# A change to a kernel

A Trainium2 kernel in raw Bass. Each change is traced through the code before it is run; then its result is given, and at the end why.

## The inputs

From the reference program:

~~~python
kernel_name = 'mk_lm_tower_d2_tok_ids768_r4_0ce7c9'
~~~

The reference program's inputs, by name, type and shape:

~~~text
x: int32 [4, 1024]
L0_tok_weight: float32 [192, 50257]
L0_attn_W_qkv: float32 [12, 16, 48]
L0_attn_b_qkv: float32 [12, 48]
L0_attn_W_out: float32 [192, 192]
L0_attn_b_out: float32 [192]
L0_ffn_router_w: float32 [192, 8]
L0_ffn_router_b: float32 [8]
L0_ffn_w1: float32 [8, 192, 512]
L0_ffn_w2: float32 [8, 192, 512]
L0_ffn_w3: float32 [8, 512, 192]
L1_attn_w_qkv: float32 [576, 192]
L1_attn_b_qkv: float32 [576]
L1_attn_w_proj: float32 [192, 192]
L1_attn_b_proj: float32 [192]
L1_attn_projection: float32 [64, 16]
L1_ffn_w_router: float32 [8, 192]
L1_ffn_expert_bias: float32 [8]
L1_ffn_Wg: float32 [8, 384, 192]
L1_ffn_Wu: float32 [8, 384, 192]
L1_ffn_Wd: float32 [8, 192, 384]
L1_ffn_sg: float32 [384, 192]
L1_ffn_su: float32 [384, 192]
L1_ffn_sd: float32 [192, 384]
~~~

## The kernel

This version passes the check below. Parts that the changes do not touch are left out, as marked.

~~~python
from contextlib import ExitStack, contextmanager
import numpy as np
import concourse.bass as bass
from concourse import mybir
F32 = mybir.dt.float32
BF16 = mybir.dt.bfloat16
I32 = mybir.dt.int32
U32 = mybir.dt.uint32
ALU = mybir.AluOpType
ACT = mybir.ActivationFunctionType
AX = mybir.AxisListType
P = 128
D = 192
DB = D - P
B, S = 4, 1024
T = B * S
NT = T // P
CT = 4
CHUNK = CT * P
TB = S // P
H, HD = 12, 16
GH = 4
NG = H // GH
# ... lines 24 to 36 left out
START = 1
CHUNKS = NT // CT
# ... lines 39 to 45 left out
    def take(self, started, from_zero=()):
        made = [self.nc.alloc_semaphore(n) for n in (*started, *from_zero)]
        self.by_name.update(zip((*started, *from_zero), made))
        self.waiting = made[:len(started)]
        return made
# ... lines 51 to 56 left out
        for sem in self.waiting:
# ... lines 58 to 61 left out
def numbered(names, n):
    return [f"{name}{i}" for name in names.split() for i in range(n)]
class Chain:
    def __init__(self, eng, sem, per_turn=0, turn=0):
        self.eng, self.sem, self.base, self.n, self.per_turn = eng, sem, turn * per_turn, 0, per_turn
    def __call__(self, ins):
        self.n += 1
        ins.then_inc(self.sem, 1)
        self.eng.wait_ge(self.sem, START + self.base + self.n)
def sems(new_sem, names):
    return {n: new_sem(n) for n in names.split()}
def layer_norm_stats(nc, dve, link, tiles, stats, mv, var_eps, var_ready):
    dve.nop(nofuse=True)
    for j, tile in enumerate(tiles):
        last = nc.vector.bn_stats(stats[:, j, :], tile)
    link(last)
    dve.nop(nofuse=True)
    for j in range(len(tiles)):
        last = nc.vector.bn_aggr(mv[:, j, :], stats[:, j, :])
    link(last)
    nc.vector.tensor_scalar(var_eps, mv[:, :, 1], EPS, None, ALU.add).then_inc(var_ready, 1)
def layer_norm_apply(nc, link, tiles, normed, mv, var_eps, std, tmp):
    link(nc.vector.reciprocal(tmp, std))
    link(nc.vector.tensor_tensor(tmp, tmp, var_eps, ALU.mult))
    link(nc.vector.tensor_tensor(tmp, tmp, std, ALU.add))
    link(nc.vector.tensor_scalar(tmp, tmp, 0.5, None, ALU.mult))
    link(nc.vector.reciprocal(tmp, tmp))
    for j, tile in enumerate(tiles):
        last = nc.vector.tensor_scalar(normed[:, j, :], tile, mv[:, j, 0:1], tmp[:, j:j + 1],
                                       ALU.subtract, ALU.mult)
    return last
def pipeline(eng, turns, start, step, finish):
    def turn(i):
        step((1, i), (0, i), (0, i + 1))
        step((0, i + 1), (1, i), (1, i + 1))
    start()
    step((0, 0), None, (1, 0))
    with eng.Fori(0, turns - 1) as i:
        turn(i)
    step((1, turns - 1), (0, turns - 1), None)
    finish()
# ... lines 103 to 107 left out
    main, rest, order = ((s.q_main, s.q_rest, Q_STACK), (s.k_main, s.k_rest, K_STACK))[which]
# ... lines 109 to 114 left out
    for which in range(2):
        for odd in range(2):
            load_stack(eng, s, b, g, which, odd)
def embed_and_project(nc, a, s):
    with ExitStack() as ctx:
        new_sem = s.semaphores
        def sb(name, shape, dt=F32):
            return ctx.enter_context(nc.sbuf_tensor("ep_" + name, shape, dt))
        h, v_nat, ps = s.h, s.v_nat, s.psum
# ... lines 124 to 130 left out
        stats = sb("stats", [P, 2, CT, 6])
        mv = sb("mv", [P, 2, CT, 2])
        var_eps = sb("var_eps", [P, 2, CT])
        std = sb("std", [P, 2, CT])
        tmp = sb("tmp", [P, 2, CT])
# ... lines 136 to 141 left out
        two = {n: [new_sem(f"ep_{n}{u}") for u in range(2)] for n in
               ("var", "std", "xn", "xt_ps", "xt", "v_ps", "high", "middle", "low")}
# ... lines 144 to 146 left out
        PS_XA, PS_XB, PS_QK, PS_V = 0, 1, 2, 5
# ... lines 148 to 199 left out
                layer_norm_stats(nc, dve, link, tiles, stats[:, u], mv[:, u], var_eps[:, u], two["var"][u])
# ... lines 201 to 224 left out
        def _(act):
# ... lines 226 to 248 left out
            def copy_v(c, half):
                k, u = divmod(c, 2)
                act.wait_ge(two["v_ps"][u], START + 2 * k + half + 1)
                first = c * CT + 2 * half
# ... lines 253 to 275 left out
            def transpose(c):
                k, u = divmod(c, 2)
                pe.wait_ge(two["xn"][u], START + k + 1)
                if c:
                    k0, u0 = divmod(c - 1, 2)
                    pe.wait_ge(two["xt"][u0], START + 2 * (k0 + 1))
                for j in range(CT):
                    nc.tensor.transpose(ps[:, PS_XA, j * P:(j + 1) * P], xn[:, u, j, 0:P], s.ident[:])
                    last = nc.tensor.transpose(ps[0:DB, PS_XB, j * P:(j + 1) * P], xn[:, u, j, P:D], s.ident[:])
                last.then_inc(two["xt_ps"][u], 1)
# ... lines 286 to 307 left out
def softmax_attention(nc, a, s):
    with ExitStack() as ctx:
        new_sem = s.semaphores
        def sb(name, shape, dt=F32):
            return ctx.enter_context(nc.sbuf_tensor("sa_" + name, shape, dt))
        ps, v_nat, attn = s.psum, s.v_nat, s.attn
        HALF = 512
        SLOTS = 3
        OUT = 4 + SLOTS
        STEPS = 2 * TB
        W = 32
        IT = HALF // P
        q_main, q_rest, k_main, k_rest, loaded = s.q_main, s.q_rest, s.k_main, s.k_rest, s.loaded
        v_ext = sb("v_ext", [P, NG, TB, GH, W])
        probs = sb("probs", [P, 2, GH, HALF])
# ... lines 323 to 329 stand in the diff
        unread = sb("unread", [P, 2, 2, HALF], BF16)
        count_up = sb("count_up", [P, P], I32)
        max_dram = nc.dram_tensor("max_rows_dram", [NG, GH * TB, P], BF16, kind="Internal").ap()
        def per_group(name):
            return [new_sem(f"sa_{name}{g}") for g in range(NG)]
        max_stored, max_loaded, v_ready = map(per_group, ("max_stored", "max_loaded", "v_ready"))
        scores_done, exp_done, pv_done, max_done = map(per_group, ("scores_done", "exp_done", "pv_done", "max_done"))
        ring_full = [new_sem(f"sa_ring_full{r}") for r in range(SLOTS)]
        ring_free = [new_sem(f"sa_ring_free{r}") for r in range(SLOTS)]
        out_copied = [new_sem(f"sa_out_copied{r}") for r in range(2)]
        inv_done, out_done, v_init, ones_row, constants = (
            new_sem("sa_" + n) for n in ("inv_done", "out_done", "v_init", "ones_row", "constants"))
        negated, lowest, differences, plain, relus, joined, rows_turned, rows_taken = (new_sem("sa_" + n) for n in (
# ... lines 343 to 345 left out
        GROUPS = B * NG
        UNITS = GH * TB * 2
        PER = UNITS // STEPS
        AHEAD = 6
# ... lines 350 to 353 left out
        PAIRS = GH // 2 * TB
        ROWS = PAIRS + 2
        before = pairs_of(0, 0, PAIRS) + pairs_of(1, 0, 2) + ["rows"] + pairs_of(1, 2, AHEAD)
        joins = [i for i in range(len(before)) if i != ROWS]
        RING0 = 0
        def split_units(n, st):
            if st < STEPS - AHEAD:
                return max_units(n + 1, (AHEAD + st) * PER, (AHEAD + st + 1) * PER) if n + 1 < GROUPS else []
            k = st - (STEPS - AHEAD)
            return max_units(n + 2, k * PER, (k + 1) * PER) if n + 2 < GROUPS else []
        def tail_units(n, st):
            tail = []
            if st == 1 and n > 0:
                tail.append(("out", n - 1, 1))
# ... lines 368 to 379 stand in the diff
        def taken(unit):
# ... lines 381 to 387 stand in the diff
                row = odd * DB + MAX_ROW
                sp.dma_start(q_rest[row:row + 1, g, :, :], rows[odd]).then_inc(max_loaded[g], 16)
        @block.sync
        def _(sp):
            for g in range(1, NG):
                load_stacks(sp, s, 0, g)
# ... lines 394 to 405 stand in the diff
                    for u in range(2):
                        sp.wait_ge(s.parts_sent[u], START + 4 * 16 * (b + 2))
                    load_stacks(sp, s, b + 1, g)
        @block.gpsimd
        def _(pool):
# ... lines 411 to 413 left out
            nc.gpsimd.memset(v_ext[:, :, :, :, HD:HD + 1], 1.0).then_inc(v_init, 1)
# ... lines 415 to 440 left out
            def divide(n, half):
                b, g = divmod(n, NG)
                pool.wait_ge(inv_done, START + 2 * n + half + 1)
                heads = turned[:, half, :].rearrange("p (i s w) -> p i s w", s=GH, w=W)
                dst = attn[:, b * TB + half * IT:b * TB + (half + 1) * IT, g * GD:(g + 1) * GD]
                nc.gpsimd.tensor_tensor(dst.rearrange("p i (s d) -> p i s d", s=GH), heads[:, :, :, 0:HD],
                                        inv[:, half].unsqueeze(3).to_broadcast([P, IT, GH, HD]), ALU.mult
                                        ).then_inc(out_done, 1)
            for n in range(NG):
                extend_v(n)
            router_constants()
            for n in range(GROUPS):
                for half in range(2):
                    divide(n, half)
                if n + NG < GROUPS:
                    extend_v(n + NG)
        @block.vector
        def _(dve):
            def maximum(unit, r, k):
                n, hd, qt, half = unit[1:]
                dve.wait_ge(ring_full[r], START + k + 1)
                nc.vector.tensor_reduce(half_max[:, n % NG, hd, qt, half:half + 1], ps[:, 4 + r, :], AX.X,
                                        ALU.max).then_inc(ring_free[r], 1)
            def combine(n, written):
                for sem, count in written:
                    dve.wait_ge(sem, count)
# ... lines 467 to 469 left out
            def invert(n, half):
                dve.wait_ge(*taken(("out", n, half)))
                heads = turned[:, half, :].rearrange("p (i s w) -> p i s w", s=GH, w=W)
                nc.vector.reciprocal(inv[:, half], heads[:, :, :, HD]).then_inc(inv_done, 1)
# ... lines 474 to 483 left out
            for i in joins:
                join(i, *before[i])
# ... lines 486 to 492 stand in the diff
                    n = combine_at[i]
                    combine(n, [taken(order[j]) for j in range(newest[n] - SLOTS + 1, newest[n] + 1)
                                if order[j][0] == "max"])
# ... lines 496 to 503 left out
        def _(act):
            def exps(n, st):
                b, g = divmod(n, NG)
                for pair in range(2):
                    act.wait_ge(scores_done[g], START + 2 * STEPS * b + 2 * st + pair + 1)
                    if pair == 0 and (n > 0 or st >= 2):
                        pn, pst = (n, st - 2) if st >= 2 else (n - 1, STEPS + st - 2)
                        act.wait_ge(pv_done[pn % NG], START + STEPS * (pn // NG) + pst + 1)
                    nc.scalar.activation(probs[:, st % 2, 2 * pair:2 * pair + 2, :], ps[:, 2 * pair:2 * pair + 2, :],
                                         ACT.Exp, scale=SCALE0).then_inc(exp_done[g], 1)
            def copy_out(n, half):
                act.wait_ge(pv_done[n % NG], START + STEPS * (n // NG) + TB * (half + 1))
                nc.scalar.copy(out_t[:, half, :], ps[:, OUT, :]).then_inc(out_copied[half], 1)
            def take_turned(n, half, r, k):
                act.wait_ge(ring_full[r], START + k + 1)
# ... lines 519 to 529 stand in the diff
                    (take_turned if unit[0] == "out" else take_rows)(*unit[1:], *turn(place[unit]))
            def difference_relu(i):
                act.wait_ge(differences, START + joins.index(i) + 1)
                if i >= 2:
# ... lines 534 to 550 stand in the diff
            for i, (n, st) in enumerate(steps):
                exps(n, st)
                if st == 0 and n > 0:
                    copy_out(n - 1, 1)
                if st == TB:
# ... lines 556 to 561 left out
        def _(pe):
            def scores(n, st, pair):
# ... lines 564 to 568 left out
                if (n, st) != (0, 0):
                    pn, pst = (n, st - 1) if st else (n - 1, STEPS - 1)
                    pe.wait_ge(exp_done[pn % NG], START + 2 * STEPS * (pn // NG) + 2 * pst + pair + 1)
# ... lines 572 to 581 left out
            def produce(unit, r, k):
# ... lines 583 to 590 left out
                if kind == "max":
                    hd, qt, half = unit[2:]
                    rows = main_rows_of(hd % 2)
                    last = nc.tensor.matmul(ps[:, 4 + r, :], q_main[rows, g, hd // 2, qt * P:(qt + 1) * P],
# ... lines 595 to 602 stand in the diff
                    for i in range(IT):
                        last = nc.tensor.transpose(ps[:, 4 + r, i * P:(i + 1) * P],
                                                   out_t[:, half, i * P:(i + 1) * P], s.ident[:])
                last.then_inc(ring_full[r], 1)
            def times_v(n, st):
# ... lines 608 to 613 left out
                pe.wait_ge(exp_done[g], START + 2 * STEPS * b + 2 * st + 2)
# ... lines 615 to 618 left out
            def differences_of(i, n, p, qt):
                done = sum(j <= i - 2 for j in joins)
                if (p, qt) == (0, 0):
                    pe.wait_ge(loaded[n], START + 16 * LOADS)
                if qt == 0:
                    pe.wait_ge(negated, START + 2 * n + p + 1)
# ... lines 625 to 631 stand in the diff
                        rows = main_rows_of(odd)
                        last = nc.tensor.matmul(ps[:, bank + odd, :], q_main[rows, n, p, queries], keys[rows],
                                                start=first, stop=not first)
                last.then_inc(differences, 1)
                if i >= 2:
                    pe.wait_ge(joined, START + 2 * done)
# ... lines 638 to 641 left out
                last.then_inc(plain, 1)
            def turn_first_rows(i):
# ... lines 644 to 652 stand in the diff
                else:
                    differences_of(i, *before[i])
# ... lines 655 to 658 left out
            for i, (n, st) in enumerate(steps):
                split, following = split_units(n, st), steps[i + 1:i + 2]
                for pair in range(2):
                    for step in following:
                        scores(*step, pair)
# ... lines 664 to 670 stand in the diff
        new_sem = s.semaphores
        def sb(name, shape, dt=F32):
            return ctx.enter_context(nc.sbuf_tensor("ca_" + name, shape, dt))
# ... lines 674 to 683 stand in the diff
        var_eps = sb("var_eps", [P, 2, CT])
        std = sb("std", [P, 2, CT])
# ... lines 686 to 699 stand in the diff
        def _(sp):
            for dst, src in s.expert_weights:
# ... lines 702 to 787 stand in the diff
            pe.wait_ge(ones, START + 2)
            def transposes(src, bank_a, bank_b):
                for j in range(CT):
# ... lines 791 to 839 stand in the diff
    def __init__(self, a, sb, new_sem, work):
        self.xt = sb("xt", [P, 2, T])
# ... lines 842 to 848 left out
        (self.loaded, self.gate_ps, self.up_ps, self.silu_done, self.up_left, self.g_done, self.down_done,
         self.y_copied, self.y_added) = (new_sem("sh_" + n) for n in (
# ... lines 851 to 860 left out
    full, half = tiles
    return [(full[:, 0], up_a[:, 0]), (full[0:DB, 1], up_a[DB:P, 1]), (full[DB:P, 1], up_b[:, 1]),
            (half[DB:P], up_b[:, 0]), (half[0:DB], up_a[0:DB, 1])]
def shared_up(nc, pe, s, n):
    sh, ps = s.shared, s.psum
    chunk, f = divmod(n, sh.PARTS)
# ... lines 867 to 875 left out
def shared_down(nc, pe, s, n):
    sh, ps = s.shared, s.psum
    chunk, f = divmod(n, sh.PARTS)
# ... lines 879 to 883 left out
        last = nc.tensor.matmul(ps[:, y + j // 2, j % 2 * D:(j % 2 + 1) * D], sh.g[:, n % 2, j * P:(j + 1) * P],
                                sh.down[:, f, :], start=(f == 0 and j % 2 == 0), stop=(f == sh.PARTS - 1),
                                skip_group_check=True)
    last.then_inc(sh.down_done, 1)
def shared_silu(nc, act, s, n):
    sh, ps = s.shared, s.psum
# ... lines 890 to 893 left out
    sh, ps = s.shared, s.psum
# ... lines 895 to 899 left out
def shared_add(nc, dve, s, chunk):
    sh, ps = s.shared, s.psum
    y = sh.banks(chunk * sh.PARTS)[2]
    dve.wait_ge(sh.down_done, START + sh.PARTS * (chunk + 1))
    for half in range(2):
        tiles = s.h[:, chunk * CT + 2 * half:chunk * CT + 2 * half + 2, :]
# ... lines 906 to 910 left out
def route(nc, a, s, layer, k_top):
    with ExitStack() as ctx:
        new_sem = s.semaphores
        def sb(name, shape, dt=F32):
            return ctx.enter_context(nc.sbuf_tensor(f"ro{layer}_" + name, shape, dt))
        NBLK, KT = blocks_of(k_top), k_top * NT
# ... lines 917 to 919 left out
        ps = s.psum
# ... lines 921 to 954 left out
        place = sb("place", [P, KT, E])
# ... lines 956 to 959 left out
             ("chain", "shifted", "exps", "chosen", "ranks", "bias", "blocks_found", "lanes_set", "tiles_set",
              "slots_found", "table")}
# ... lines 962 to 996 left out
        def _(pe):
# ... lines 998 to 1015 left out
            else:
                done = 0
                shared_up(nc, pe, s, shared_units[0])
                for i, n in enumerate(shared_units):
# ... lines 1020 to 1024 left out
                    elif i > RANKS_AFTER + 1:
                        table(done, table_until(i))
                        done = table_until(i)
        @block.scalar
        def _(act):
# ... lines 1030 to 1052 left out
            done = 0
            for i, n in enumerate(shared_units):
# ... lines 1055 to 1058 left out
                if i > RANKS_AFTER + 1:
                    set_tiles(done, table_until(i))
                    done = table_until(i)
# ... lines 1062 to 1064 left out
        def _(dve):
# ... lines 1066 to 1119 left out
            link(nc.vector.tensor_tensor(place[:], place[:], chosen[:].rearrange("p k t e -> p (k t) e"), ALU.mult))
            link(nc.vector.tensor_reduce(place_f[:], place[:], AX.X, ALU.add))
            link(nc.vector.tensor_copy(place_i[:], place_f[:]))
            link(nc.vector.tensor_scalar(place_i[:], place_i[:], P.bit_length() - 1, None, ALU.arith_shift_right))
# ... lines 1124 to 1129 stand in the diff
                    dve.wait_ge(m["table"], START + i - TABLE_BUFS + BATCH)
                nc.vector.tensor_tensor(in_block[:, bufs, :], over(block_f.unsqueeze(1), [P, BATCH, NBLK]),
                                        over(place_block[:, tiles].unsqueeze(2), [P, BATCH, NBLK]), ALU.is_equal
# ... lines 1133 to 1160 left out
def experts(nc, a, s, layer, k_top, x_tokens, y_rows, out):
    with ExitStack() as ctx:
        new_sem = s.semaphores
        def sb(name, shape, dt=F32):
            return ctx.enter_context(nc.sbuf_tensor(f"ex{layer}_" + name, shape, dt))
        F = (F0, F1)[layer]
        FC = F // P
        PAIRS = blocks_of(k_top) // 2
        ROWS = k_top * T
        ps = s.psum
        up_a, up_b, down = s.up_a, s.up_b, s.down
        x = sb("x", [P, 2, D])
        tokens = sb("tokens", [P, 4], U32)
# ... lines 1174 to 1283 left out
            def step(k):
                for u in range(2):
                    activate(k, u)
                    half_weights(k + 1, u)
                copy_x(k + 1)
# ... lines 1289 to 1321 left out
            def step(k, following):
                for u in range(2):
                    product(k, u)
                    if following:
                        full_weights(k + 1, u)
                for u in range(2):
                    take_y(k, u)
# ... lines 1329 to 1430 left out
            def step(k, following):
                w = Weights(k)
                full_rows(k)
                if following:
                    for u in range(2):
                        load_owner(k + 1, u)
                down_project(k, 0, w)
                if following:
                    transpose_x(k + 1)
                down_project(k, 1, w)
                if following:
                    half_rows(k + 1)
# ... lines 1443 to 1464 left out
def relu_attention_and_close(nc, a, s, y_rows):
    with ExitStack() as ctx:
        new_sem = s.semaphores
        def sb(name, shape, dt=F32):
            return ctx.enter_context(nc.sbuf_tensor("ra_" + name, shape, dt))
        h, attn, ps, sh = s.h, s.attn, s.psum, s.shared
# ... lines 1471 to 1474 left out
        PAIRS = H // HEADS
# ... lines 1476 to 1478 left out
        SLOTS = 6
# ... lines 1480 to 1485 left out
        stats = sb("stats", [P, 2, CT, 6])
        mv = sb("mv", [P, 2, CT, 2])
        var_eps = sb("var_eps", [P, 2, CT])
        std = sb("std", [P, 2, CT])
        tmp = sb("tmp", [P, 2, CT])
# ... lines 1491 to 1502 left out
        rows = attn[:, 2 * CT:4 * CT, :].rearrange("p (u j) d -> p u j d", u=2)
# ... lines 1504 to 1506 left out
        rows_ta = sb("rows_ta", [P, 2, CHUNK])
        rows_tb = sb("rows_tb", [DB + 1, 2, CHUNK])
        x2 = s.x2
# ... lines 1510 to 1515 left out
        ones_row, chain2, var2, std2_done, x2_done = (new_sem("rc_" + n) for n in (
            "ones", "chain", "var", "std", "x2"))
# ... lines 1518 to 1528 left out
        order = sum(front(0), [])
# ... lines 1530 to 1545 left out
        at, taken = {}, [0] * SLOTS
        for n, unit in enumerate(order + closing):
# ... lines 1548 to 1605 left out
            def tiles_of(c):
                return [h[:, c * CT + j, :] for j in range(CT)]
# ... lines 1608 to 1748 left out
            def copy_rows(c):
                if c >= 2:
                    act.wait_ge(*full(("po", c - 2, 1)))
                for i, dst in enumerate((rows_ta[:, c % 2, :], rows_tb[0:DB, c % 2, :])):
                    unit = ("rows", c, i)
                    act.wait_ge(*full(unit))
                    nc.scalar.copy(dst, ps[0:(P, DB)[i], bank(unit), :]).then_inc(ring_free[bank(unit)], 1)
            def copy_x2(c):
                for w in range(2):
                    unit = ("x2", c, w)
                    act.wait_ge(*full(unit))
                    nc.scalar.copy(sh.xt[:, w, c * CHUNK:(c + 1) * CHUNK], ps[:, bank(unit), :]
                                   ).then_inc(ring_free[bank(unit)], 1)
            def copy_logits(c):
                unit = ("lg", c, 0)
                act.wait_ge(*full(unit))
                nc.scalar.copy(s.logits[:, c * CT:(c + 1) * CT, :],
                               ps[:, bank(unit), 0:CT * E].rearrange("p (t e) -> p t e", e=E)
                               ).then_inc(ring_free[bank(unit)], 1)
# ... lines 1768 to 1816 left out
        def _(pe):
# ... lines 1818 to 1821 left out
            def transpose(c, w):
                pe.wait_ge(normed, START + c + 1)
                pe.wait_ge(xt_done, START + 2 * c + w)
                for j in range(CT):
                    last = nc.tensor.transpose(ps[:, PS_X, j * P:(j + 1) * P], xn[:, c % 2, j, w * DB:w * DB + P],
                                               s.ident[:])
                last.then_inc(xt_full, 1)
# ... lines 1829 to 1940 left out
            def transpose_rows(c):
                for i in range(2):
                    pe.wait_ge(*left(("out", c, i)))
                transpose_tiles(attn[:, c % 2 * CT:(c % 2 + 1) * CT, :], close_units(c, ["rows"]),
                                (slice(0, P), slice(P, D)))
            def transpose_x2(c):
                pe.wait_ge(x2_done, START + c + 1)
                transpose_tiles(x2[:, c % 2], close_units(c, ["x2"]), (slice(0, P), slice(DB, D)))
# ... lines 1949 to 1963 left out
            def compute_logits(c):
                for w in range(2):
                    pe.wait_ge(*left(("x2", c, w)))
                unit = ("lg", c, 0)
                claim([unit])
                for j in range(CT):
                    toks = slice(c * CHUNK + j * P, c * CHUNK + (j + 1) * P)
                    dst = ps[:, bank(unit), j * E:(j + 1) * E]
                    nc.tensor.matmul(dst, sh.xt[:, 0, toks], wr_a[:], start=True, stop=False)
                    last = nc.tensor.matmul(dst, sh.xt[HIGH, 1, toks], wr_b[HIGH], start=False, stop=True)
                last.then_inc(ring_full[bank(unit)], 1)
# ... lines 1975 to 2072 left out
EMBED = (["ep_" + n for n in ("ids", "weights", "ones", "ident", "qk_ps", "v_left", "link", "pool_link", "rest")]
         + numbered("ep_var ep_std ep_xn ep_xt_ps ep_xt ep_v_ps ep_high ep_middle ep_low", 2),
         numbered("ep_gathered", TB))
ATTENTION = (numbered("sa_max_stored sa_max_loaded sa_v_ready sa_scores_done sa_exp_done sa_pv_done sa_max_done", NG)
# ... lines 2077 to 2084 stand in the diff
def experts_names(layer):
    names = [f"ex{layer}_{n}" for n in ("x_ps", "xt", "half", "gate_ps", "silu", "up_ps", "g", "y_ps", "y", "w_a",
                                        "w_b", "tokens_taken")]
# ... lines 2088 to 2095 left out
def expert_weights(nc, a, s, layer):
    up_a, up_b, down = (a[f"e{layer}_{n}"] for n in ("up_a", "up_b", "down"))
    F = up_a.shape[3]
    with ExitStack() as ctx:
        def sb(name, shape):
            return ctx.enter_context(nc.sbuf_tensor(f"w_e{layer}_{name}", shape, F32))
        s.up_a, s.up_b, s.down = sb("up_a", [P, 2, E, F]), sb("up_b", [P, E, F]), sb("down", [P, E, F // P, D])
        s.expert_weights = up_loads((s.up_a[:], s.up_b[:]), up_a[:, :, 0:E], up_b[:, :, 0:E])
        s.expert_weights.append((s.down[:], down[:, 0:E]))
        s.n_expert_loads = len(s.expert_weights)
        s.experts_loaded = s.semaphores(f"experts{layer}_loaded")
        s.x_saved = [s.semaphores(f"x{layer}_saved{u}") for u in range(2)]
        yield
def tower(nc, a, out):
    with ExitStack() as ctx:
        def sb(name, shape, dt=F32):
            return ctx.enter_context(nc.sbuf_tensor(name, shape, dt))
        def scratch(name, shape, dt=F32):
            return nc.dram_tensor(name, shape, dt, kind="Internal").ap()
        s = Stores()
        s.psum = ctx.enter_context(nc.psum_tensor("psum", [P, 8, 512], F32))
        s.h = sb("h", [P, NT, D])
        s.attn = sb("attn", [P, NT, D])
        s.ident = sb("ident", [P, P])
        s.logits = sb("logits", [P, NT, E])
# ... lines 2121 to 2130 left out
        sem = s.semaphores = Semaphores(nc)
        lasting = sem.take(LASTING)
        sem.following = sem.take(*EMBED)
        engines = (nc.sync, nc.scalar, nc.vector, nc.tensor)
        for n, started in enumerate(lasting + sem.waiting):
            engines[n % len(engines)].sem_inc(started, START)
        nc.all_engine_barrier()
        s.out_weights, s.relu_weights = sem("out_weights"), sem("relu_weights")
        s.loaded = [sem(f"stacks_loaded{g}") for g in range(NG)]
        s.parts_sent = [sem(f"ep_sent{u}") for u in range(2)]
        with (nc.sbuf_tensor("v_nat", [P, NT, D], F32) as s.v_nat,
              nc.sbuf_tensor("q_main", [P, NG, GH // 2, S], BF16) as s.q_main,
              nc.sbuf_tensor("q_rest", [P, NG, GH // 2, S], BF16) as s.q_rest,
              nc.sbuf_tensor("k_main", [P, NG, GH // 2, S], BF16) as s.k_main,
              nc.sbuf_tensor("k_rest", [P, NG, GH // 2, S], BF16) as s.k_rest,
              nc.sbuf_tensor("qk_split", [P, 2, 3, PARTS, CHUNK], BF16) as s.qk_split):
            sem.ahead(*ATTENTION)
# ... lines 2148 to 2154 stand in the diff
            route(nc, a, s, 0, 1)
            sem.ahead(*RELU)
            experts(nc, a, s, 0, 1, s.x_tokens[0], y_rows[0], out)
        with ExitStack() as layer:
            def shared_sb(name, shape):
                return layer.enter_context(nc.sbuf_tensor("sh_" + name, shape, F32))
            s.work = shared_sb("work", [P, H * CHUNK])
            s.shared = SharedExpert(a, shared_sb, sem, s.work)
# ... lines 2163 to 2168 left out
            s.x2 = layer.enter_context(nc.sbuf_tensor("x2_1", [P, 2, CT, D], F32))
            s.x_saved = [sem(f"x1_saved{u}") for u in range(2)]
            sem.ahead(*route_names(1))
            relu_attention_and_close(nc, a, s, y_rows[0])
            with expert_weights(nc, a, s, 1):
                sem.ahead(*experts_names(1))
# ... lines 2175 to 2179 left out
def _layouts(x, L0_tok_weight, L0_attn_W_qkv, L0_attn_b_qkv, L0_attn_W_out, L0_attn_b_out, L0_ffn_router_w,
# ... lines 2181 to 2184 left out
    def rows_of(w, n):
# ... lines 2186 to 2243 left out
~~~

## The check

Each version is built for the chip and then run in the instruction-level simulator with its race detector on. The run must end, and the outputs must be finite and agree with the reference within bounds. A version can fail by a data race, a semaphore race, a deadlock, NaN or inf, wrong values, a read of memory that it has not written, or a refusal by the build. The simulator fills memory that was never written with NaN and refuses most reads of bytes that still belong to an earlier tile.

## Change 1, to the kernel above

~~~diff
--- before.py
+++ after.py
@@ -323,7 +323,7 @@
         out_t = sb("out_t", [P, 2, HALF])
         half_max = sb("half_max", [P, NG, GH, TB, 2])
         row_max = sb("row_max", [P, NG, GH, TB])
-        max_rows = sb("max_rows", [HD, NG, 2, P], BF16)
+        max_rows = sb("max_rows", [GH * TB, NG, P], BF16)
         inv = sb("inv", [P, 2, IT, GH])
         turned = sb("turned", [P, 2, HALF])
         k_neg = sb("k_neg", [P, 2, GH // 2, HALF], BF16)
@@ -368,12 +368,12 @@
             if st == TB + 1:
                 tail.append(("out", n, 0))
             if st == STEPS - AHEAD + 1 and n + 1 < GROUPS:
-                tail += [("rows", n + 1, 0), ("rows", n + 1, 1)]
+                tail.append(("rows", n + 1))
             if st == STEPS - 1 and n == GROUPS - 1:
                 tail.append(("out", n, 1))
             return tail
         steps = [(n, st) for n in range(GROUPS) for st in range(STEPS)]
-        order = [u for n, st in steps for u in split_units(n, st) + tail_units(n, st)]
+        order = [u for n, st in steps for u in split_units(n, st)[:2] + tail_units(n, st) + split_units(n, st)[2:]]
         place = {u: i for i, u in enumerate(order)}
         def turn(i):
             return (RING0 + i) % SLOTS, (RING0 + i) // SLOTS
@@ -381,7 +381,7 @@
             r, k = turn(place[unit])
             return ring_free[r], START + k + 1
         def load_max(sp, g, b):
-            sp.dma_start(max_dram[g].rearrange("(u k) t -> k u t", u=2), max_rows[:, g, :, :]).then_inc(max_stored[g], 16)
+            sp.dma_start(max_dram[g], max_rows[:, g, :]).then_inc(max_stored[g], 16)
             sp.wait_ge(max_stored[g], START + 16 * (b + 1))
             rows = max_dram[g].rearrange("(o s u k) t -> u o s (k t)", o=1, u=2, k=TB)
             for odd in range(2):
@@ -394,12 +394,11 @@
             for dst, src in s.out_loads(a, 0):
                 sp.dma_start(dst, src).then_inc(s.out_weights, 16)
             s.semaphores.make_ready(sp)
-            sp.wait_ge(rows_taken, START + 2)
+            sp.wait_ge(rows_taken, START + 1)
             load_max(sp, 0, 0)
             for n in range(GROUPS - 1):
                 b, g = divmod(n, NG)
-                for u in range(2):
-                    sp.wait_ge(*taken(("rows", n + 1, u)))
+                sp.wait_ge(*taken(("rows", n + 1)))
                 load_max(sp, (n + 1) % NG, (n + 1) // NG)
                 if b + 1 < B:
                     sp.wait_ge(scores_done[g], START + 2 * STEPS * (b + 1))
@@ -486,7 +485,7 @@
                 if i == PAIRS - 1:
                     combine(0, [(joined, START + 2 * PAIRS)])
             newest = {n: max(i for i, u in enumerate(order) if u[:2] == ("max", n)) for n in range(1, GROUPS)}
-            combine_at = {min(newest[n] + SLOTS, place[("rows", n, 0)]): n for n in newest}
+            combine_at = {min(newest[n] + SLOTS, place[("rows", n)]): n for n in newest}
             invert_at = {place[u] + 2 * PER: u[1:] for u in order if u[0] == "out"}
             for i, unit in enumerate(order):
                 if i in combine_at:
@@ -519,11 +518,11 @@
                 if n > 0:
                     act.wait_ge(out_done, START + 2 * n + half - 1)
                 nc.scalar.copy(turned[:, half, :], ps[:, 4 + r, :]).then_inc(ring_free[r], 1)
-            def take_rows(n, u, r, k):
+            def take_rows(n, r, k):
                 act.wait_ge(ring_full[r], START + k + 1)
                 if n >= NG:
                     act.wait_ge(max_stored[n % NG], START + 16 * (n // NG))
-                nc.scalar.activation(max_rows[:, n % NG, u, :], ps[0:HD, 4 + r, 0:P], ACT.Identity, scale=-1.0
+                nc.scalar.activation(max_rows[:, n % NG, :], ps[0:GH * TB, 4 + r, 0:P], ACT.Identity, scale=-1.0
                                      ).then_inc(ring_free[r], 1)
             def take_tail(n, st):
                 for unit in tail_units(n, st):
@@ -534,17 +533,19 @@
                     act.wait_ge(joined, START + 2 * sum(j <= i - 2 for j in joins))
                 bank = 4 * (i % 2)
                 nc.scalar.activation(probs[:, i % 2, 0:2, :], ps[:, bank:bank + 2, :], ACT.Relu).then_inc(relus, 1)
-            for g in range(2):
+            def negate(g):
                 act.wait_ge(loaded[g], START + 16 * LOADS)
                 for p in range(GH // 2):
                     nc.scalar.activation(k_neg[:, g, p, :], k_main[:, g, p, HALF:2 * HALF], ACT.Identity, scale=-1.0
                                          ).then_inc(negated, 1)
+            negate(0)
             for i in range(len(before)):
+                if i == PAIRS - 1:
+                    negate(1)
                 if i == ROWS:
-                    for u in range(2):
-                        act.wait_ge(rows_turned, START + u + 1)
-                        nc.scalar.activation(max_rows[:, 0, u, :], ps[0:HD, 4 * (i % 2) + u, 0:P], ACT.Identity, scale=-1.0
-                                             ).then_inc(rows_taken, 1)
+                    act.wait_ge(rows_turned, START + 1)
+                    nc.scalar.activation(max_rows[:, 0, :], ps[0:GH * TB, 4 * (i % 2), 0:P], ACT.Identity, scale=-1.0
+                                         ).then_inc(rows_taken, 1)
                 else:
                     difference_relu(i)
             act.wait_ge(joined, START + 2 * len(joins))
@@ -595,8 +596,7 @@
                                             k_main[rows, g, hd // 2, half * 512:(half + 1) * 512], start=True, stop=True)
                 elif kind == "rows":
                     heads = row_max[:, g].rearrange("p s t -> p (s t)")
-                    last = nc.tensor.transpose(ps[0:HD, 4 + r, 0:P], heads[:, unit[2] * HD:(unit[2] + 1) * HD],
-                                               s.ident[:])
+                    last = nc.tensor.transpose(ps[0:GH * TB, 4 + r, 0:P], heads, s.ident[:])
                 else:
                     half = unit[2]
                     pe.wait_ge(out_copied[half], START + n + 1)
@@ -625,7 +625,7 @@
                 if i >= 2:
                     pe.wait_ge(relus, START + done)
                 if i == ROWS + 2:
-                    pe.wait_ge(rows_taken, START + 2)
+                    pe.wait_ge(rows_taken, START + 1)
                 bank, queries = 4 * (i % 2), slice(qt * P, (qt + 1) * P)
                 for keys, first in ((k_main[:, n, p, 0:HALF], True), (k_neg[:, n, p, :], False)):
                     for odd in range(2):
@@ -644,9 +644,7 @@
                 pe.wait_ge(max_done[0], START + 1)
                 pe.wait_ge(relus, START + sum(j <= i - 2 for j in joins))
                 heads = row_max[:, 0].rearrange("p s t -> p (s t)")
-                for u in range(2):
-                    nc.tensor.transpose(ps[0:HD, 4 * (i % 2) + u, 0:P], heads[:, u * HD:(u + 1) * HD], s.ident[:]
-                                        ).then_inc(rows_turned, 1)
+                nc.tensor.transpose(ps[0:GH * TB, 4 * (i % 2), 0:P], heads, s.ident[:]).then_inc(rows_turned, 1)
             for i in range(len(before)):
                 if i == ROWS:
                     turn_first_rows(i)
@@ -664,7 +662,7 @@
                 for unit in split[:2]:
                     produce(unit, *turn(place[unit]))
                 times_v(n, st)
-                for unit in split[2:] + tail_units(n, st):
+                for unit in tail_units(n, st) + split[2:]:
                     produce(unit, *turn(place[unit]))
 def close_attention(nc, a, s):
     with ExitStack() as ctx:
@@ -674,10 +672,8 @@
         h, attn, ps = s.h, s.attn, s.psum
         RB = DB + 1
         wo_a, wo_b, wr_a, wr_b = s.wo_a, s.wo_b, s.wr_a, s.wr_b
-        rows = sb("rows", [P, 2, CT, D])
         rows_ta = sb("rows_ta", [P, 2, CHUNK])
         rows_tb = sb("rows_tb", [DB + 1, 2, CHUNK])
-        x2 = s.x2
         x2_t = sb("x2_t", [P, 2, 2, CHUNK])
         stats = sb("stats", [P, 2, CT, 6])
         mv = sb("mv", [P, 2, CT, 2])
@@ -686,14 +682,14 @@
         tmp = sb("tmp", [P, 2, CT])
         weights = s.out_weights
         ones, chain = (new_sem("ca_" + n) for n in ("ones", "chain"))
-        two = {n: [new_sem(f"ca_{n}{u}") for u in range(2)] for n in
-               ("rows", "rows_ps", "rows_act", "out_ps", "var", "std", "x2", "x2_ps", "x2_act", "x2_dve",
-                "logits_ps", "logits", "added")}
+        rows_ps, out_ps, x2_done, x2_ps, logits_ps, logits_copied = (new_sem("ca_" + n) for n in (
+            "rows_ps", "out_ps", "x2", "x2_ps", "logits_ps", "logits"))
+        rows_act, var, std_done, x2_act, x2_dve, added = (new_sem("ca_" + n) for n in (
+            "rows_act", "var", "std", "x2_act", "x2_dve", "added"))
         block = ctx.enter_context(nc.Block(no_gpsimd_drain=True))
         PS_A, PS_B, PS_O, PS_XA, PS_XB, PS_L = 0, 1, 2, 4, 5, 6
-        def tiles_of(chunk, first=0, n=CT):
-            u, k = chunk
-            return bass.ds(k * TB + (u * CT + first), n)
+        def tiles_of(c, first=0, n=CT):
+            return slice(c * CT + first, c * CT + first + n)
         def x2_cols(u, w, rows_of=slice(0, P), j=0, n=CHUNK):
             return x2_t[rows_of, u, w, j:j + n]
         @block.sync
@@ -702,86 +698,70 @@
                 sp.dma_start(dst, src).then_inc(s.experts_loaded, 16)
             s.semaphores.make_ready(sp)
             tokens = s.x_tokens[0].rearrange("(t p) d -> p t d", p=P)
-            with sp.Fori(0, B) as k:
-                for u in range(2):
-                    sp.wait_ge(two["x2"][u], START + k + 1)
-                    sp.dma_start(tokens[:, tiles_of((u, k)), :], x2[:, u]).then_inc(s.x_saved[u], 16)
-        def before(sem, u, k):
-            return (sem[1], START + k) if u == 0 else (sem[0], START + k + 1)
+            for c in range(CHUNKS):
+                sp.wait_ge(x2_done, START + c + 1)
+                sp.dma_start(tokens[:, tiles_of(c), :], attn[:, tiles_of(c), :]).then_inc(s.x_saved[c % 2], 16)
         @block.gpsimd
         def _(pool):
-            def take(u, k):
-                pool.wait_ge(two["rows_ps"][u], START + k)
-                pool.nop(nofuse=True)
-                nc.gpsimd.tensor_copy(rows[:, u], attn[:, tiles_of((u, k)), :]).then_inc(two["rows"][u], 1)
-                pool.wait_ge(two["rows"][u], START + k + 1)
-            def step(this, prev, nxt):
-                if nxt:
-                    take(*nxt)
-            take(0, 0)
             s.semaphores.clear_past()
-            pipeline(pool, B, lambda: None, step, lambda: None)
         @block.vector
         def _(dve):
             nc.vector.memset(rows_tb[DB:DB + 1, :, :], 1.0).then_inc(ones, 1)
             nc.vector.memset(x2_t[DB:DB + 1, :, 1, :], 1.0).then_inc(ones, 1)
-            def copy_x2(u, k):
-                dve.wait_ge(two["x2_ps"][u], START + k + 1)
-                dve.wait_ge(two["logits_ps"][u], START + k)
+            link = Chain(dve, chain)
+            def copy_x2(c):
+                dve.wait_ge(x2_ps, START + c + 1)
+                if c >= 2:
+                    dve.wait_ge(logits_ps, START + c - 1)
                 rows_of = slice(0, DB)
-                nc.vector.tensor_copy(x2_cols(u, 1, rows_of), ps[rows_of, PS_XB, :]).then_inc(two["x2_dve"][u], 1)
-            def copy_logits(u, k):
-                dve.wait_ge(two["logits_ps"][u], START + k + 1)
-                nc.vector.tensor_copy(s.logits[:, tiles_of((u, k)), :],
+                nc.vector.tensor_copy(x2_cols(c % 2, 1, rows_of), ps[rows_of, PS_XB, :]).then_inc(x2_dve, 1)
+            def copy_logits(c):
+                dve.wait_ge(logits_ps, START + c + 1)
+                nc.vector.tensor_copy(s.logits[:, tiles_of(c), :],
                                       ps[:, PS_L, 0:CT * E].rearrange("p (t e) -> p t e", e=E)
-                                      ).then_inc(two["logits"][u], 1)
-            def step(this, prev, nxt):
-                u, k = this
-                link = Chain(dve, chain, 7, 2 * k + u)
+                                      ).then_inc(logits_copied, 1)
+            for c in range(CHUNKS):
+                u = c % 2
                 for half in range(2):
-                    dve.wait_ge(two["out_ps"][u], START + 2 * k + half + 1)
-                    tiles = h[:, tiles_of(this, 2 * half, 2), :]
+                    dve.wait_ge(out_ps, START + 2 * c + half + 1)
+                    tiles = h[:, tiles_of(c, 2 * half, 2), :]
                     nc.vector.tensor_tensor(tiles, tiles, ps[:, PS_O + half, 0:2 * D].rearrange(
-                        "p (t d) -> p t d", d=D), ALU.add).then_inc(two["added"][u], 1)
-                if prev:
-                    copy_x2(*prev)
-                dve.wait_ge(two["added"][u], START + 2 * k + 2)
-                tiles = [h[:, k * TB + (u * CT + j), :] for j in range(CT)]
-                layer_norm_stats(nc, dve, link, tiles, stats[:, u], mv[:, u], var_eps[:, u], two["var"][u])
-                dve.wait_ge(two["std"][u], START + k + 1)
-                dve.wait_ge(two["x2_ps"][u], START + k)
-                dve.wait_ge(s.x_saved[u], START + 16 * k)
-                layer_norm_apply(nc, link, tiles, x2[:, u], mv[:, u], var_eps[:, u], std[:, u],
-                                 tmp[:, u]).then_inc(two["x2"][u], 1)
-                if prev:
-                    copy_logits(*prev)
-            def finish():
-                copy_x2(1, B - 1)
-                copy_logits(1, B - 1)
-            pipeline(dve, B, lambda: None, step, finish)
+                        "p (t d) -> p t d", d=D), ALU.add).then_inc(added, 1)
+                if c:
+                    copy_x2(c - 1)
+                dve.wait_ge(added, START + 2 * c + 2)
+                tiles = [h[:, c * CT + j, :] for j in range(CT)]
+                layer_norm_stats(nc, dve, link, tiles, stats[:, u], mv[:, u], var_eps[:, u], var)
+                dve.wait_ge(std_done, START + c + 1)
+                layer_norm_apply(nc, link, tiles, attn[:, tiles_of(c), :], mv[:, u], var_eps[:, u], std[:, u],
+                                 tmp[:, u]).then_inc(x2_done, 1)
+                if c:
+                    copy_logits(c - 1)
+            copy_x2(CHUNKS - 1)
+            copy_logits(CHUNKS - 1)
         @block.scalar
         def _(act):
-            def copy_rows(u, k):
-                act.wait_ge(two["rows_ps"][u], START + k + 1)
-                act.wait_ge(two["out_ps"][u], START + 2 * k)
-                nc.scalar.copy(rows_ta[:, u, :], ps[:, PS_A, :]).then_inc(two["rows_act"][u], 1)
-                nc.scalar.copy(rows_tb[0:DB, u, :], ps[0:DB, PS_B, :]).then_inc(two["rows_act"][u], 1)
-            def copy_x2(u, k):
-                act.wait_ge(two["x2_ps"][u], START + k + 1)
-                act.wait_ge(two["logits_ps"][u], START + k)
-                nc.scalar.copy(x2_cols(u, 0), ps[:, PS_XA, :]).then_inc(two["x2_act"][u], 1)
-            def step(this, prev, nxt):
-                u, k = this
-                if prev:
-                    copy_x2(*prev)
-                if nxt:
-                    copy_rows(*nxt)
-                act.wait_ge(two["var"][u], START + k + 1)
-                nc.scalar.activation(std[:, u], var_eps[:, u], ACT.Sqrt).then_inc(two["std"][u], 1)
-            def start():
-                act.wait_ge(ones, START + 2)
-                copy_rows(0, 0)
-            pipeline(act, B, start, step, lambda: copy_x2(1, B - 1))
+            def copy_rows(c):
+                act.wait_ge(rows_ps, START + c + 1)
+                if c >= 2:
+                    act.wait_ge(out_ps, START + 2 * (c - 1))
+                nc.scalar.copy(rows_ta[:, c % 2, :], ps[:, PS_A, :]).then_inc(rows_act, 1)
+                nc.scalar.copy(rows_tb[0:DB, c % 2, :], ps[0:DB, PS_B, :]).then_inc(rows_act, 1)
+            def copy_x2(c):
+                act.wait_ge(x2_ps, START + c + 1)
+                if c >= 2:
+                    act.wait_ge(logits_ps, START + c - 1)
+                nc.scalar.copy(x2_cols(c % 2, 0), ps[:, PS_XA, :]).then_inc(x2_act, 1)
+            act.wait_ge(ones, START + 2)
+            copy_rows(0)
+            for c in range(CHUNKS):
+                if c:
+                    copy_x2(c - 1)
+                if c + 1 < CHUNKS:
+                    copy_rows(c + 1)
+                act.wait_ge(var, START + c + 1)
+                nc.scalar.activation(std[:, c % 2], var_eps[:, c % 2], ACT.Sqrt).then_inc(std_done, 1)
+            copy_x2(CHUNKS - 1)
         @block.tensor
         def _(pe):
             pe.wait_ge(weights, START + 64)
@@ -791,49 +771,52 @@
                     nc.tensor.transpose(ps[:, bank_a, j * P:(j + 1) * P], src[:, j, 0:P], s.ident[:])
                     last = nc.tensor.transpose(ps[0:DB, bank_b, j * P:(j + 1) * P], src[:, j, P:D], s.ident[:])
                 return last
-            def transpose_rows(u, k):
-                pe.wait_ge(two["rows"][u], START + k + 1)
-                sem, done = two["rows_act"], 2 * k if u == 0 else 2 * (k + 1)
-                pe.wait_ge(sem[1 - u], START + done)
-                transposes(rows[:, u], PS_A, PS_B).then_inc(two["rows_ps"][u], 1)
-            def transpose_x2(u, k):
-                pe.wait_ge(two["x2"][u], START + k + 1)
-                pe.wait_ge(*before(two["x2_act"], u, k))
-                pe.wait_ge(*before(two["x2_dve"], u, k))
-                transposes(x2[:, u], PS_XA, PS_XB).then_inc(two["x2_ps"][u], 1)
-            def project_out(u, k):
-                pe.wait_ge(two["rows_act"][u], START + 2 * (k + 1))
-                pe.wait_ge(two["added"][1 - u], START + 2 * (k + u))
+            def transpose_rows(c):
+                if c:
+                    pe.wait_ge(rows_act, START + 2 * c)
+                transposes(attn[:, tiles_of(c), :], PS_A, PS_B).then_inc(rows_ps, 1)
+            def transpose_x2(c):
+                pe.wait_ge(x2_done, START + c + 1)
+                if c:
+                    pe.wait_ge(x2_act, START + c)
+                    pe.wait_ge(x2_dve, START + c)
+                transposes(attn[:, tiles_of(c), :], PS_XA, PS_XB).then_inc(x2_ps, 1)
+            def project_out(c):
+                u = c % 2
+                pe.wait_ge(rows_act, START + 2 * (c + 1))
+                if c:
+                    pe.wait_ge(added, START + 2 * c)
                 for half in range(2):
                     for j in range(2):
                         toks = slice((2 * half + j) * P, (2 * half + j + 1) * P)
                         dst = ps[:, PS_O + half, j * D:(j + 1) * D]
                         nc.tensor.matmul(dst, rows_ta[:, u, toks], wo_a[:], start=True, stop=False)
                         last = nc.tensor.matmul(dst, rows_tb[:, u, toks], wo_b[:], start=False, stop=True)
-                    last.then_inc(two["out_ps"][u], 1)
-            def compute_logits(u, k):
-                pe.wait_ge(two["x2_act"][u], START + k + 1)
-                pe.wait_ge(two["x2_dve"][u], START + k + 1)
-                pe.wait_ge(*before(two["logits"], u, k))
+                    last.then_inc(out_ps, 1)
+            def compute_logits(c):
+                u = c % 2
+                pe.wait_ge(x2_act, START + c + 1)
+                pe.wait_ge(x2_dve, START + c + 1)
+                if c:
+                    pe.wait_ge(logits_copied, START + c)
                 for j in range(CT):
                     dst = ps[:, PS_L, j * E:(j + 1) * E]
                     rows_of = slice(0, RB)
                     nc.tensor.matmul(dst, x2_cols(u, 0, slice(0, P), j * P, P), wr_a[:], start=True, stop=False)
                     last = nc.tensor.matmul(dst, x2_cols(u, 1, rows_of, j * P, P), wr_b[rows_of],
                                             start=False, stop=True)
-                last.then_inc(two["logits_ps"][u], 1)
-            def step(this, prev, nxt):
-                project_out(*this)
-                if prev:
-                    transpose_x2(*prev)
-                if nxt:
-                    transpose_rows(*nxt)
-                if prev:
-                    compute_logits(*prev)
-            def finish():
-                transpose_x2(1, B - 1)
-                compute_logits(1, B - 1)
-            pipeline(pe, B, lambda: transpose_rows(0, 0), step, finish)
+                last.then_inc(logits_ps, 1)
+            transpose_rows(0)
+            for c in range(CHUNKS):
+                project_out(c)
+                if c:
+                    transpose_x2(c - 1)
+                if c + 1 < CHUNKS:
+                    transpose_rows(c + 1)
+                if c:
+                    compute_logits(c - 1)
+            transpose_x2(CHUNKS - 1)
+            compute_logits(CHUNKS - 1)
 class SharedExpert:
     PARTS = F1 // P
     LOADS = 6
@@ -1124,6 +1107,9 @@
             link(nc.vector.tensor_copy(place_block[:], place_i[:]))
             link(nc.vector.tensor_scalar(place_slot[:], place_block[:], float(P), None, ALU.mult))
             link(nc.vector.tensor_tensor(place_slot[:], place_f[:], place_slot[:], ALU.subtract))
+            if layer == 0:
+                for u in range(2):
+                    dve.wait_ge(s.x_saved[u], START + 16 * B)
             for i in range(0, KT, BATCH):
                 bufs, tiles = slice(i % TABLE_BUFS, i % TABLE_BUFS + BATCH), slice(i, i + BATCH)
                 if i >= TABLE_BUFS:
@@ -2077,8 +2063,8 @@
              + numbered("sa_ring_full sa_ring_free", 3) + numbered("sa_out_copied", 2)
              + ["sa_" + n for n in ("inv_done", "out_done", "v_init", "ones_row", "constants", "negated", "lowest",
                                     "differences", "plain", "relus", "joined", "rows_turned", "rows_taken")],)
-CLOSE = (["ca_ones", "ca_chain"] + numbered("ca_rows ca_rows_ps ca_rows_act ca_out_ps ca_var ca_std ca_x2 ca_x2_ps "
-                                            "ca_x2_act ca_x2_dve ca_logits_ps ca_logits ca_added", 2),)
+CLOSE = (["ca_" + n for n in ("ones", "chain", "rows_ps", "rows_act", "out_ps", "var", "std", "x2", "x2_ps", "x2_act",
+                              "x2_dve", "logits_ps", "logits", "added")],)
 def route_names(layer):
     return ([f"ro{layer}_{n}" for n in ("chain", "shifted", "exps", "chosen", "ranks", "bias", "blocks_found",
                                         "lanes_set", "tiles_set", "slots_found", "table")],)
@@ -2148,7 +2134,7 @@
             embed_and_project(nc, a, s)
             sem.ahead(*CLOSE)
             softmax_attention(nc, a, s)
-        with expert_weights(nc, a, s, 0), nc.sbuf_tensor("x2_0", [P, 2, CT, D], F32) as s.x2:
+        with expert_weights(nc, a, s, 0):
             sem.ahead(*route_names(0))
             close_attention(nc, a, s)
             sem.ahead(*experts_names(0))
~~~

### Trace

1. The hunks, in order.
- `max_rows` becomes `[GH * TB, NG, P]`, that is 32 partitions by 3 by 128, BF16.
- `tail_units` puts one `("rows", n + 1)` in place of two. `order` places the tail between `split[:2]` and `split[2:]`, and PE's last loop issues it that way.
- `load_max`, `take_rows`, `produce`, `turn_first_rows` and the `rows_taken` waits go from two halves to one (counts 2 → 1).
- `combine_at` uses `place[("rows", n)]`.
- `negate(1)` moves to `i == PAIRS - 1` on ACT.
- `close_attention` drops `rows` and `x2`, normalizes in place into `attn`, is unrolled over 8 chunks, and uses 14 single semaphores. Pool keeps only `clear_past()`.
- `route` layer 0 waits on `x_saved` before the table loop. `CLOSE` is renamed and `x2_0` is gone.

2. Shapes of the row path. `row_max[:, g]` is `[P, 4, 8]`, so `heads` is `[128, 32]`. Its transpose is `[32, 128]` fp32 into `ps[0:32, bank, 0:128]`, 512 bytes in one bank. ACT reads that PSUM range and writes 32 BF16 partitions in SBUF, which is legal. `max_dram[g]` is `[32, 128]`. The old map `(u k) t -> k u t` put row 16u+k from half u; the new transpose puts column 16u+k at partition 16u+k. The DRAM order is the same, and the reading rearrange is unchanged.

3. First rows. `before` holds 16 pairs, 2 pairs, then "rows", so `ROWS = 18` and the bank is `4 * (18 % 2) = 0`. PE waits for `relus` through pair 16, the last reader of banks 0 and 1 of that parity. `rows_turned` rises once, ACT waits for START + 1 and raises `rows_taken` once. SP and PE (at i = 20, the next user of bank 0) wait for START + 1. Does any wait keep the old count? The printed ones all moved, so this closes.

4. Negation. `negate(0)` gives `negated` START + 1 and + 2, and `negate(1)` gives + 3 and + 4. PE needs START + 3 at i = 16, the first pair of group 1. ACT issues `negate(1)` before relu 15. Could ACT hang on `loaded[1]`? SP issues `load_stacks(sp, s, 0, g)` for g = 1, 2 as its first work, waiting on nothing from ACT there. Of ACT's relus, PE at i = 15 needs only those through 13. No cycle.

5. Ring order. `PER = 64 // 16 = 4`. In step 9 the order is m, m, out(n,0), m, m; in step 11 it is m, m, rows, m, m. PE issues `split[:2]`, `times_v`, tail, `split[2:]`, which matches. ACT takes only tail units and DVE only max units, each in `order` order, so slot r and turn k agree on all engines.

6. Does the earlier reuse deadlock? Where the splits of steps i and i+1 are not empty, a tail unit at place t in step i has t+1 and t+2 in the same step, so t+3 is the first unit of step i+1 and sits before `times_v(i+1)`. PE waits there for ACT's take of t. ACT's exact call point for `take_tail` is left out. If ACT takes it in iteration i or i+1, it comes after `exps(i+1)` at the latest, which needs pv of i−1 and scores of i+1, both issued. Even in iteration i+2, `exps(i+2)` needs scores(i+2), issued at the head of PE's step i+1, and pv of i. None needs `times_v(i+1)`.

7. `combine` after the reorder. It waits on places newest−2 to newest, but filters to "max". Now newest−2 is out(n,0), so one slot is not waited on. Is the max at newest−5, in that slot, finished? PE must have found that slot free before producing newest−2; the claim is in the left-out lines of `produce`, though `ring_free` serves it. PE produces newest−1 later, and DVE's `maximum` of newest−1 waits for its `ring_full`. Given that claim, the chain orders newest−5 before `combine`. Newest−3 shares the slot of newest, and newest−4 that of newest−1. The filter leaves no hole.

8. Combine position. Newest+3 lies in step 10 and rows at newest+7. For the last group the splits are empty, rows is newest+1, and `min` selects it, before PE's rows unit needs `max_done`. The inverts at place + 8: out(10,0) at p is followed by m, m, rows, out, out, out, so the order has length p+7 and this invert falls past the end. In the old order it fell past the end too (length p+6), so the same four remain for the left-out finishing lines.

9. Close, semaphores. The names taken are ones, chain, rows_ps, out_ps, x2, x2_ps, logits_ps, logits, rows_act, var, std, x2_act, x2_dve and added: 14, each in `CLOSE`. `Chain(dve, chain)` with base 0 counts 7 per chunk to 56, and is made once outside the loop, so counts continue.

10. Close, in-place `attn`. DVE overwrites tiles of chunk c in `layer_norm_apply`. PE's last read of the attention values there is `transpose_rows(c)`. The chain is `rows_ps` → ACT `rows_act` 2(c+1) → `project_out(c)` → `out_ps` → DVE. For c = 0, 3 and 7 it holds alike. `transpose_x2(c)` and the SP store wait for `x2_done` c+1. Nothing printed in this block rewrites those tiles.

11. Buffers by parity. `rows_ta[u]` for c = 2: ACT waits out_ps START + 2, which is chunk 0 done. `x2_t[u]` for c = 2: both writers wait logits_ps START + 1, chunk 0 done. PS_A/PS_B: `rows_act` 2c. PS_O: `added` 2c. PS_XA/PS_XB: x2_act and x2_dve at c. PS_L: `logits_copied` c. `std[:, u]` is last read in a linked DVE step of chunk c−2, before the later `var`. All close.

12. Progress for middle c = 3. PE does project(3), x2(2), rows(4), logits(2). ACT does copy_x2(2), copy_rows(4) with out_ps 6, then Sqrt(3). DVE adds 3, does copy_x2(2), stats 3, waits for std 4, applies, then copy_logits(2). PE's three first items need added 6, x2_done 3 and rows_act 8, all from earlier work. Last trip: no rows(8), then copy_x2(7) and logits(7). It ends.

13. Removed pool work. Before, `take(0, 0)` waited for a pool instruction before `clear_past()`, and Pool itself read `attn`. Now PE reads tiles 28..31, written by Pool's `divide(11, 1)`, and the clear comes first. Does anything order them? No printed line waits for the last `out_done`. The close of the softmax block must do it; its declaration is left out, as is `clear_past`. The close block carries `no_gpsimd_drain=True`, and if softmax's does too, the all-engine barrier must cover the divide. The Tile description of such barriers says drain plus wait on five engines, and the Trainium skill's PSUM page says a drain waits for the engine to go idle. PE's read of tile 28 also comes seven chunks later, but time alone is not an order. This remains the open risk.

14. Saves. `x_saved[c % 2]` gets four DMAs, now several in flight. The DMA page warns that an intermediate count says nothing then; the new DVE wait is for START + 64, the total, which is sound. The source is `attn`, which outlives the block. Removing `x2_0` only frees space; a use of `s.x2` in left-out layer 0 lines cannot be ruled out.

15. Weighing. No printed line gives a fault that is certain. The riskiest access is PE's read of `attn` after Pool's last divides, together with the earlier clear, closed only by the barrier between blocks. The in-place write is closed by `dve.wait_ge(out_ps, START + 2 * c + half + 1)`. The forecast is a pass, with a race through step 13 as the main alternative.

Verdict before the run: it passes the check (chance of passing: 77 in 100).

### Result

The version failed with a data race.

~~~text
RaceCondition: Single-core race (core 0)
READ(attn) without proper synchronization with prior op WRITE(attn) which is Pool instruction #114, but this READ is only synchronized with Pool instructions through #113.
Prior Instruction I-1660 :  PL TensorTensor wait:S[sa_inv_done]>=24 out=[dt.float32@attn_set+4736:[[6144, 128], [192, 4], [1, 64]]] in=[dt.float32@sa_turned_set:[[1024, 128], [32, 16], [1, 16]], dt.float32@sa_inv_set:[[32, 128], [1, 16], [0, 16]]] op=AluOpType.mult  update:S[sa_out_done]++1
Current Instruction I-9696 :  PE Matmult out=[dt.float32@psum_set+512:[[4096, 64], [1, 128]]] in=[dt.float32@ident_set:[[128, 128], [1, 128]], dt.float32@attn_set+4736:[[6144, 128], [1, 64]]] start_tensor_calc=True stop_tensor_calc=True is_transpose=True tile_size=(128, 64) tile_position=(0, 0) 
~~~

## Trying a fix

Step 13 named this risk. Pool #114 waits for `sa_inv_done` 24, so it is `divide(11, 0)`; offset 4736 is tile 24, column 128, which `transpose_rows(6)` reads. PE must wait for the last `out_done` in the softmax block, before Pool's later `clear_past()`.

~~~diff
--- before.py
+++ after.py
@@ -665,4 +665,5 @@
                 for unit in tail_units(n, st) + split[2:]:
                     produce(unit, *turn(place[unit]))
+            pe.wait_ge(out_done, START + 2 * GROUPS)
 def close_attention(nc, a, s):
     with ExitStack() as ctx:
~~~

Twelve groups give 24 divides, so the wait for START + 24 covers #114 and the divide after it, hence tiles 24 to 31. PE has issued every unit by then, so ACT, DVE and Pool can finish without it. The block's end likely orders this wait before the clear. The main risk is a later fault in the unrolled close or in layer 0's routing, which the stop at chunk 6 could hide. Chance of passing: 85 in 100.

The patched version passed the check.

The run confirms that PE's wait for START + 24 removes the race; the patched version was not run on a chip. It cures the fault and keeps the whole change. PE now waits for the last divides before chunk 0, though chunk 6 is the first to read a tile that they write. "PE must wait" is too strong: a wait in Pool would likely serve, given the left-out block end. The order of this wait before the clear also rests on left-out lines.

## Why change 1 failed

The GPSIMD page of the Trainium skill says that a write completes when it has landed, and that completion gates only what waits on the instruction's semaphore. The highest printed wait on `out_done` was ACT's START + 22, which proves 22 divides. Before the change, Pool's own copy into `rows`, Pool's wait behind each such copy and PE's wait on `two["rows"]` protected the read. By that rule the order is missing on a chip too; whether stale bytes would be read after six chunks was not tried.

The trace in hindsight. Step 13 found the place and left it open, but leaned on the claim that the barrier "must cover the divide". The support was the drain of a loop's back edge, which says nothing of this block's end, and a PSUM page rule that holds only where a drain stands. That page also says that a sequencer instruction waits for dispatch, not completion. The close block prints `no_gpsimd_drain=True`, a sign that Pool's completion is not to be assumed at a block's end.

The step also took only tiles 28..31 and `divide(11, 1)`. `divide(11, 0)` and tiles 24..27 were uncovered as well, and chunk 6 reads those first. Counting `out_done` to START + 24 against ACT's last wait, and asking what the deleted `take` had ordered, would have shown it.

Step 15 named this access as the riskiest, yet counted it as closed by the barrier and forecast a pass. Step 10's in-place writes to the tiles of chunks 6 and 7 hang on the same gap, which the patched version closes.

To carry over. When a change deletes a same-engine copy that stood between a Pool producer and another engine, recount the producer's completion semaphore to the last increment whose bytes are read, and find a wait for that count in the reader or ordered before it. A block's end replaces that wait only if it is known to wait for Pool's completion, and a Pool drain may be switched off there.
